# A change to a kernel

A Trainium2 kernel in Tile for eight cores. Each change is traced through the code before it is run; then its result is given, and at the end why.

## The reference

~~~python
import numpy as np
import jax
import jax.numpy as jnp
def _softmax(x, axis=-1):
    return jax.nn.softmax(x, axis=axis)
def _gelu(x):
    return jax.nn.gelu(x, approximate=True)
def _silu(x):
    return jax.nn.silu(x)
def _sigmoid(x):
    return jax.nn.sigmoid(x)
def _layernorm(x, axis=-1, eps=1e-5):
    m = jnp.mean(x, axis=axis, keepdims=True)
    v = jnp.var(x, axis=axis, keepdims=True)
    return (x - m) / jnp.sqrt(v + eps)
def _scatter_add(tgt, idx, src, axis=0):
    return tgt.at[idx].add(src)
def _segment_sum(src, seg, n):
    return jax.ops.segment_sum(src, seg, n)
kernel_name = 'mk_rec_standalone_d1_rec_0c4865'
def setup_float32(seed: int = 0):
    np.random.seed(seed)
    _w = jnp.asarray
    def _rec_inputs():
        import jax
        import jax.numpy as jnp
        _rk = jax.random.key(0)
        r_inputs = -0.000292821 + 1.00034 * jax.random.normal(jax.random.fold_in(_rk, 1), (4096, 32, 64), jnp.float32)
        return r_inputs
    r_inputs = _rec_inputs()
    def _L0_rec_setup():
        import jax, jax.numpy as jnp
        import numpy as np
        F = 32
        def _pair_indices(f):
            i_idx, j_idx = np.triu_indices(f, k=1)
            return (jnp.asarray(i_idx), jnp.asarray(j_idx))
        key = jax.random.key(0)
        k1, k2 = jax.random.split(key)
        B, D = (2048, 64)
        P = F * (F - 1) // 2
        inputs = jax.random.normal(k1, (B, F, D), dtype=jnp.float32)
        W = jax.random.normal(k2, (P, D, D), dtype=jnp.float32) * (1.0 / np.sqrt(D))
        return {'inputs': inputs, 'W': W}
    _L0_rec_all = _L0_rec_setup()
    _L0_rec_in = {k: v for k, v in _L0_rec_all.items() if k in ('W', )}
    del _L0_rec_all
    return {
        "r_inputs": r_inputs,
        "L0_rec_W": _L0_rec_in["W"],
    }
def reference_float32(r_inputs, L0_rec_W):
    import jax
    import jax.numpy as jnp
    def _L0_rec_ref(inputs, W):
        import jax, jax.numpy as jnp
        import numpy as np
        F = 32
        def _pair_indices(f):
            i_idx, j_idx = np.triu_indices(f, k=1)
            return (jnp.asarray(i_idx), jnp.asarray(j_idx))
        i_idx, j_idx = _pair_indices(F)
        vi = inputs[:, i_idx, :]
        vj = inputs[:, j_idx, :]
        vdotw = jnp.einsum('bpd,pde->bpe', vi, W)
        inter = vdotw * vj
        B = inputs.shape[0]
        return inter.reshape(B, -1)
    y = _L0_rec_ref(r_inputs, L0_rec_W)
    return y
def setup_inputs():
    return {k: jnp.asarray(v).astype(jnp.bfloat16) for k, v in setup_float32(0).items()}
def reference(**inputs):
    out = reference_float32(**{k: v.astype(jnp.float32) for k, v in inputs.items()})
    return jax.tree.map(lambda v: v.astype(jnp.bfloat16), out)
~~~

## The kernel

This version passes the check below.

~~~python
from concourse import bass, mybir, masks
from concourse.libnrt import ArmIdentity
from concourse.kernels.custom_comms.operand import get_peer_info
GROUPS = [list(range(8))]
F, D, B = 32, 64, 4096
NT = 4
P_PAIRS = F * (F - 1) // 2
NCH = 8
CU = P_PAIRS // NCH
CC = CU * D
def input_shard_spec():
    return {"r_inputs": (("core_a", "core_b", "hbm"), None, None)}
def off(i):
    return i * (2 * F - i - 1) // 2
def segments(p0, p1):
    res = []
    for i in range(F - 1):
        a, b = max(p0, off(i)), min(p1, off(i + 1))
        if a < b:
            res.append((i, a - off(i), b - off(i)))
    return res
def wbase(i):
    return sum(F - 1 - k for k in range(i % 2, i, 2)) * D
def kernel(tc, ins, outs):
    nc = tc.nc
    bf = mybir.dt.bfloat16
    f32 = mybir.dt.float32
    x, w, out = ins["r_inputs"], ins["L0_rec_W"], outs[0]
    xf = x.rearrange("b f d -> b (f d)")
    WC = sum(F - 1 - k for k in range(0, F, 2)) * D
    pid = nc.sync.partition_id()
    arms = [ArmIdentity(k, n=128) for k in range(128)]
    phys = {a.logical: a.pa for a in arms}
    with (
        tc.tile_pool(name="const", bufs=1) as cpool,
        tc.tile_pool(name="xp", bufs=NT) as xpool,
        tc.tile_pool(name="xt", bufs=2) as xtpool,
        tc.tile_pool(name="stg", bufs=3) as spool,
        tc.tile_pool(name="ps", bufs=2, space=bass.MemoryType.PSUM) as ppool,
    ):
        ident = cpool.tile([128, 128], bf, name="ident")
        masks.make_identity(nc, ident[:])
        W = cpool.tile([128, WC], bf, name="W")
        slots = [None] + [cpool.tile([128, CC], bf, name=f"slot{r}") for r in range(1, 8)]
        xts = []
        for t in range(NT):
            xt_ = xpool.tile([128, F * D], bf, name="x")
            nc.sync.dma_start(out=xt_[:], in_=xf[t * 128:(t + 1) * 128, :])
            xts.append(xt_)
            if t == 0:
                for i in range(F - 1):
                    n = F - 1 - i
                    h = (i % 2) * D
                    nc.scalar.dma_start(
                        out=W[h:h + D, wbase(i):wbase(i) + n * D].rearrange("d (p e) -> d p e", e=D),
                        in_=w[off(i):off(i) + n].rearrange("p d e -> d p e"))
        with tc.collective(replica_groups=GROUPS, shared_outs=[s[:] for s in slots[1:]], sems=9) as cc:
            credit, local = cc.sems[7], cc.sems[8]
            for t in range(NT):
                xb = xts[t]
                xT = xtpool.tile([128, 16 * 128], bf, name="xT")
                for g in range(2):
                    pt = ppool.tile([128, 2048], bf, name="pt", tag="ps")
                    for q in range(8):
                        c = g * 8 + q
                        nc.tensor.transpose(pt[:, q * 128:(q + 1) * 128], xb[:, c * 128:(c + 1) * 128], ident[:])
                    nc.scalar.copy(xT[:, g * 1024:(g + 1) * 1024], pt[:, 0:1024])
                for c in range(NCH):
                    k = t * NCH + c
                    stg = spool.tile([128, CC], bf, name="stg")
                    p0 = c * CU
                    for (i, j0, j1) in segments(p0, p0 + CU):
                        n = (j1 - j0) * D
                        h = (i % 2) * D
                        ps = ppool.tile([128, 2048], f32, name="ps", tag="ps")
                        for s in range(0, n, 512):
                            e = min(n, s + 512)
                            nc.tensor.matmul(
                                ps[:, s:e],
                                lhsT=xT[h:h + D, (i // 2) * 128:(i // 2 + 1) * 128],
                                rhs=W[h:h + D, wbase(i) + j0 * D + s: wbase(i) + j0 * D + e],
                                start=True, stop=True)
                        o = (off(i) + j0 - p0) * D
                        xo = (i + 1 + j0) * D
                        nc.vector.tensor_mul(stg[:, o:o + n], ps[:, 0:n], xb[:, xo:xo + n])
                    for arm in tc.SwitchCoreId([mybir.EngineType.Pool], n=128):
                        r = arm.logical % 8
                        chip = arm.logical - r
                        if r == 0:
                            for q in range(1, 8):
                                peer = get_peer_info(arm.pa, phys[chip + q])
                                if k > 0:
                                    m = peer.peer_dma_mask
                                    cc.remote_sem_update(credit, pid=peer.peer_pid, routing_id=peer.peer_routing_id,
                                                         dma_engine_mask=m & -m, release=[slots[q][:]], local_sem=local)
                            if k > 0:
                                cc.wait_inc(local, 7, block_collective=True)
                            for q in range(1, 8):
                                back = get_peer_info(phys[chip + q], arm.pa)
                                cc.wait_inc(cc.sems[q - 1], back.peer_dma_mask.bit_count(), acquire=[slots[q][:]])
                        else:
                            peer = get_peer_info(arm.pa, phys[chip])
                            if k > 0:
                                cc.wait_inc(credit, 1, block_collective=True)
                            cc.remote_dma(slots[r][:], stg[:], remote_sem=cc.sems[r - 1], pid=peer.peer_pid,
                                          routing_id=peer.peer_routing_id, dma_engine_mask=peer.peer_dma_mask, local_sem=local)
                            cc.wait_inc(local, peer.peer_dma_mask.bit_count(), acquire_for_writing=[stg[:]],
                                        block_collective=True)
                    cols = slice(c * CC, (c + 1) * CC)
                    for q in range(8):
                        src = stg if q == 0 else slots[q]
                        row = q * NT * 128 + t * 128
                        nc.sync.dma_start(out=out[row:row + 128, cols], in_=src[:], cond=(pid == 0))
~~~

## The check

Each version is built for the chip and then run in the instruction-level simulator with its race detector on. The run must end, and the outputs must be finite and agree with the reference within bounds. A version can fail by a data race, a semaphore race, a deadlock, NaN or inf, wrong values, a read of memory that it has not written, or a refusal by the build. The simulator fills memory that was never written with NaN and refuses most reads of bytes that still belong to an earlier tile. Tile gives a tile its slot at its first write; tiles of one tag take their slots in the order in which the code first writes them, while other ready work may be reordered; a deadlock over slots is found when the kernel is built.

## Change 1, to the kernel above

~~~diff
--- before.py
+++ after.py
@@ -8,8 +8,10 @@
 NCH = 8
 CU = P_PAIRS // NCH
 CC = CU * D
+CUTS = [0, 8, 32, CU]
+X_FROM = {5: 1, 2: 2, 3: 3}
 def input_shard_spec():
-    return {"r_inputs": (("core_a", "core_b", "hbm"), None, None)}
+    return {}
 def off(i):
     return i * (2 * F - i - 1) // 2
 def segments(p0, p1):
@@ -19,95 +21,170 @@
         if a < b:
             res.append((i, a - off(i), b - off(i)))
     return res
-def wbase(i):
-    return sum(F - 1 - k for k in range(i % 2, i, 2)) * D
+def w_layout():
+    lay, widths = [], []
+    for c in range(NCH):
+        at, pos = [0, 0], {}
+        for i, j0, j1 in segments(c * CU, (c + 1) * CU):
+            pos[i] = at[i % 2] - j0 * D
+            at[i % 2] += (j1 - j0) * D
+        lay.append(pos)
+        widths.append(at)
+    return lay, widths
 def kernel(tc, ins, outs):
     nc = tc.nc
     bf = mybir.dt.bfloat16
     f32 = mybir.dt.float32
+    POOL = mybir.EngineType.Pool
     x, w, out = ins["r_inputs"], ins["L0_rec_W"], outs[0]
     xf = x.rearrange("b f d -> b (f d)")
-    WC = sum(F - 1 - k for k in range(0, F, 2)) * D
+    lay, widths = w_layout()
     pid = nc.sync.partition_id()
-    arms = [ArmIdentity(k, n=128) for k in range(128)]
-    phys = {a.logical: a.pa for a in arms}
+    phys = {a.logical: a.pa for a in (ArmIdentity(k, n=128) for k in range(128))}
+    NSUB = len(CUTS) - 1
     with (
         tc.tile_pool(name="const", bufs=1) as cpool,
-        tc.tile_pool(name="xp", bufs=NT) as xpool,
         tc.tile_pool(name="xt", bufs=2) as xtpool,
         tc.tile_pool(name="stg", bufs=3) as spool,
         tc.tile_pool(name="ps", bufs=2, space=bass.MemoryType.PSUM) as ppool,
     ):
         ident = cpool.tile([128, 128], bf, name="ident")
-        masks.make_identity(nc, ident[:])
-        W = cpool.tile([128, WC], bf, name="W")
-        slots = [None] + [cpool.tile([128, CC], bf, name=f"slot{r}") for r in range(1, 8)]
-        xts = []
-        for t in range(NT):
-            xt_ = xpool.tile([128, F * D], bf, name="x")
-            nc.sync.dma_start(out=xt_[:], in_=xf[t * 128:(t + 1) * 128, :])
-            xts.append(xt_)
-            if t == 0:
-                for i in range(F - 1):
-                    n = F - 1 - i
+        W = [cpool.tile([128, max(widths[c])], bf, name=f"W{c}") for c in range(NCH)]
+        xts = [cpool.tile([128, F * D], bf, name=f"x{t}") for t in range(NT)]
+        xh = cpool.tile([128, F * D], bf, name="xh")
+        slots = cpool.tile([128, 7, CC], bf, name="slots")
+        shared = [slots[:]] + [W[c][:] for c in range(1, NCH)] + [xts[t][:] for t in range(1, NT)]
+        def load_w(c, p0, p1, cond=None):
+            for i, j0, j1 in segments(p0, p1):
+                h = (i % 2) * D
+                b = lay[c][i]
+                kw = {} if cond is None else {"cond": cond}
+                nc.scalar.dma_start(
+                    out=W[c][h:h + D, b + j0 * D:b + j1 * D].rearrange("d (p e) -> d p e", e=D),
+                    in_=w[off(i) + j0:off(i) + j1].rearrange("p d e -> d p e"), **kw)
+        with tc.collective(replica_groups=GROUPS, shared_outs=shared, sems=8 + 1 + (NSUB - 1) + (NCH - 1) + (NT - 1)) as cc:
+            arr = [None] + list(cc.sems[0:7])
+            credit, local = cc.sems[7], cc.sems[8]
+            sub_sem = list(cc.sems[9:9 + NSUB - 1])
+            w_sem = [None] + list(cc.sems[9 + NSUB - 1:9 + NSUB - 1 + NCH - 1])
+            x_sem = [None] + list(cc.sems[9 + NSUB - 1 + NCH - 1:])
+            masks.make_identity(nc, ident[:])
+            XA = (CUTS[1] + 1) * D
+            nc.sync.dma_start(out=xts[0][:, 0:XA], in_=xf[bass.ds(pid * (NT * 128), 128), 0:XA])
+            load_w(0, CUTS[0], CUTS[1])
+            nc.sync.dma_start(out=xts[0][:, XA:F * D], in_=xf[bass.ds(pid * (NT * 128), 128), XA:F * D])
+            for s in range(1, NSUB):
+                load_w(0, CUTS[s], CUTS[s + 1])
+            def transposes(t, xT, c0, c1, copy):
+                for g in range(c0, c1, 8):
+                    n = min(8, c1 - g)
+                    pt = ppool.tile([128, 2048], bf, name="pt", tag="ps")
+                    for q in range(n):
+                        c = g + q
+                        nc.tensor.transpose(pt[:, q * 128:(q + 1) * 128], xts[t][:, c * 128:(c + 1) * 128], ident[:])
+                    copy(xT[:, g * 128:(g + n) * 128], pt[:, 0:n * 128])
+            def compute(t, c, p0, p1, xT, stg):
+                for (i, j0, j1) in segments(p0, p1):
+                    n = (j1 - j0) * D
                     h = (i % 2) * D
-                    nc.scalar.dma_start(
-                        out=W[h:h + D, wbase(i):wbase(i) + n * D].rearrange("d (p e) -> d p e", e=D),
-                        in_=w[off(i):off(i) + n].rearrange("p d e -> d p e"))
-        with tc.collective(replica_groups=GROUPS, shared_outs=[s[:] for s in slots[1:]], sems=9) as cc:
-            credit, local = cc.sems[7], cc.sems[8]
+                    b = lay[c][i] + j0 * D
+                    ps = ppool.tile([128, 2048], f32, name="ps", tag="ps")
+                    for s in range(0, n, 512):
+                        e = min(n, s + 512)
+                        nc.tensor.matmul(ps[:, s:e], lhsT=xT[h:h + D, (i // 2) * 128:(i // 2 + 1) * 128],
+                                         rhs=W[c][h:h + D, b + s:b + e], start=True, stop=True)
+                    o = (off(i) + j0 - c * CU) * D
+                    xo = (i + 1 + j0) * D
+                    nc.vector.tensor_mul(stg[:, o:o + n], ps[:, 0:n], xts[t][:, xo:xo + n])
+            def send(peer, dst, src, sem):
+                cc.remote_dma(dst, src, remote_sem=sem, pid=peer.peer_pid, routing_id=peer.peer_routing_id,
+                              dma_engine_mask=peer.peer_dma_mask, local_sem=local)
+                cc.wait_inc(local, peer.peer_dma_mask.bit_count(), acquire_for_writing=[src], block_collective=True)
+            def core_arms():
+                for arm in tc.SwitchCoreId([POOL], n=128):
+                    r = arm.logical % 8
+                    chip = arm.logical - r
+                    peers = [get_peer_info(arm.pa, phys[chip + q]) for q in range(8)]
+                    back = [get_peer_info(phys[chip + q], arm.pa).peer_dma_mask.bit_count() for q in range(8)]
+                    yield r, peers, back
+            def store(src, row, c0, c1):
+                nc.sync.dma_start(out=out[row:row + 128, c0:c1], in_=src, cond=(pid == 0))
+            def store_all(t, c0, c1, s0):
+                rows = out.rearrange("(r t p) c -> p r t c", r=8, p=128)
+                nc.sync.dma_start(out=rows[:, 1:8, t, c0:c1], in_=slots[:, :, s0:s0 + c1 - c0], cond=(pid == 0))
+            def aux(k, r, peers, back):
+                for c in range(1, NCH):
+                    if max(c - 2, 0) != k:
+                        continue
+                    halves = [W[c][h * D:(h + 1) * D, 0:widths[c][h]] for h in range(2)]
+                    if r == 0:
+                        cc.wait_inc(w_sem[c], 2 * back[c], acquire=halves)
+                    elif r == c:
+                        for a in halves:
+                            send(peers[0], a, a, w_sem[c])
+                if k == 3:
+                    for q, t in X_FROM.items():
+                        if r == 0:
+                            cc.wait_inc(x_sem[t], back[q], acquire=[xts[t][:]])
+                        elif r == q:
+                            send(peers[0], xts[t][:], xh[:], x_sem[t])
+            pid_a = None
             for t in range(NT):
-                xb = xts[t]
                 xT = xtpool.tile([128, 16 * 128], bf, name="xT")
-                for g in range(2):
-                    pt = ppool.tile([128, 2048], bf, name="pt", tag="ps")
-                    for q in range(8):
-                        c = g * 8 + q
-                        nc.tensor.transpose(pt[:, q * 128:(q + 1) * 128], xb[:, c * 128:(c + 1) * 128], ident[:])
-                    nc.scalar.copy(xT[:, g * 1024:(g + 1) * 1024], pt[:, 0:1024])
+                if t == 0:
+                    transposes(t, xT, 0, 1, nc.vector.tensor_copy)
+                    transposes(t, xT, 1, 9, nc.scalar.copy)
+                    transposes(t, xT, 9, 16, nc.scalar.copy)
+                else:
+                    transposes(t, xT, 0, 16, nc.scalar.copy)
                 for c in range(NCH):
                     k = t * NCH + c
                     stg = spool.tile([128, CC], bf, name="stg")
-                    p0 = c * CU
-                    for (i, j0, j1) in segments(p0, p0 + CU):
-                        n = (j1 - j0) * D
-                        h = (i % 2) * D
-                        ps = ppool.tile([128, 2048], f32, name="ps", tag="ps")
-                        for s in range(0, n, 512):
-                            e = min(n, s + 512)
-                            nc.tensor.matmul(
-                                ps[:, s:e],
-                                lhsT=xT[h:h + D, (i // 2) * 128:(i // 2 + 1) * 128],
-                                rhs=W[h:h + D, wbase(i) + j0 * D + s: wbase(i) + j0 * D + e],
-                                start=True, stop=True)
-                        o = (off(i) + j0 - p0) * D
-                        xo = (i + 1 + j0) * D
-                        nc.vector.tensor_mul(stg[:, o:o + n], ps[:, 0:n], xb[:, xo:xo + n])
-                    for arm in tc.SwitchCoreId([mybir.EngineType.Pool], n=128):
-                        r = arm.logical % 8
-                        chip = arm.logical - r
+                    if k == 0:
+                        for s in range(NSUB):
+                            compute(t, c, CUTS[s], CUTS[s + 1], xT, stg)
+                            store(stg[:, CUTS[s] * D:CUTS[s + 1] * D], t * 128, CUTS[s] * D, CUTS[s + 1] * D)
+                        for s in range(NSUB):
+                            a, b = CUTS[s] * D, CUTS[s + 1] * D
+                            for r, peers, back in core_arms():
+                                sem = arr if s == NSUB - 1 else [sub_sem[s]] * 8
+                                if r == 0:
+                                    if s < NSUB - 1:
+                                        cc.wait_inc(sub_sem[s], sum(back[1:]), acquire=[slots[:, :, a:b]])
+                                    else:
+                                        for q in range(1, 8):
+                                            cc.wait_inc(arr[q], back[q], acquire=[slots[:, q - 1, a:b]])
+                                else:
+                                    send(peers[0], slots[:, r - 1, a:b], stg[:, a:b], sem[r])
+                                if s == NSUB - 1:
+                                    aux(k, r, peers, back)
+                            if s < NSUB - 1:
+                                store_all(t, a, b, a)
+                            else:
+                                for q in range(1, 8):
+                                    store(slots[:, q - 1, a:b], q * NT * 128 + t * 128, a, b)
+                        pid_a = nc.scalar.partition_id()
+                        for c2 in range(1, NCH):
+                            load_w(c2, c2 * CU, (c2 + 1) * CU, cond=(pid_a != 0))
+                        for t2 in range(1, NT):
+                            nc.scalar.dma_start(out=xts[t2][:], in_=xf[bass.ds(pid_a * (NT * 128) + t2 * 128, 128), :],
+                                                cond=(pid_a != 0))
+                        nc.scalar.dma_start(out=xh[:], in_=xf[bass.ds((pid_a % NT) * 128, 128), :], cond=(pid_a > 1))
+                        continue
+                    compute(t, c, c * CU, (c + 1) * CU, xT, stg)
+                    for r, peers, back in core_arms():
                         if r == 0:
                             for q in range(1, 8):
-                                peer = get_peer_info(arm.pa, phys[chip + q])
-                                if k > 0:
-                                    m = peer.peer_dma_mask
-                                    cc.remote_sem_update(credit, pid=peer.peer_pid, routing_id=peer.peer_routing_id,
-                                                         dma_engine_mask=m & -m, release=[slots[q][:]], local_sem=local)
-                            if k > 0:
-                                cc.wait_inc(local, 7, block_collective=True)
+                                m = peers[q].peer_dma_mask
+                                cc.remote_sem_update(credit, pid=peers[q].peer_pid, routing_id=peers[q].peer_routing_id,
+                                                     dma_engine_mask=m & -m, release=[slots[:, q - 1, :]], local_sem=local)
+                            cc.wait_inc(local, 7, block_collective=True)
                             for q in range(1, 8):
-                                back = get_peer_info(phys[chip + q], arm.pa)
-                                cc.wait_inc(cc.sems[q - 1], back.peer_dma_mask.bit_count(), acquire=[slots[q][:]])
+                                cc.wait_inc(arr[q], back[q], acquire=[slots[:, q - 1, :]])
                         else:
-                            peer = get_peer_info(arm.pa, phys[chip])
-                            if k > 0:
-                                cc.wait_inc(credit, 1, block_collective=True)
-                            cc.remote_dma(slots[r][:], stg[:], remote_sem=cc.sems[r - 1], pid=peer.peer_pid,
-                                          routing_id=peer.peer_routing_id, dma_engine_mask=peer.peer_dma_mask, local_sem=local)
-                            cc.wait_inc(local, peer.peer_dma_mask.bit_count(), acquire_for_writing=[stg[:]],
-                                        block_collective=True)
-                    cols = slice(c * CC, (c + 1) * CC)
-                    for q in range(8):
-                        src = stg if q == 0 else slots[q]
-                        row = q * NT * 128 + t * 128
-                        nc.sync.dma_start(out=out[row:row + 128, cols], in_=src[:], cond=(pid == 0))
+                            cc.wait_inc(credit, 1, block_collective=True)
+                            send(peers[0], slots[:, r - 1, :], stg[:], arr[r])
+                        aux(k, r, peers, back)
+                    store(stg[:], t * 128, c * CC, (c + 1) * CC)
+                    for q in range(1, 8):
+                        store(slots[:, q - 1, :], q * NT * 128 + t * 128, c * CC, (c + 1) * CC)
~~~

### Trace

1. The diff, hunk by hunk.
 - The shard spec becomes `{}`, so `x` is addressed whole, by `pid * 512`.
 - `wbase` gives way to `w_layout`: eight tiles W0..W7, packed per chunk.
 - The pool `xp` goes. x0..x3, `xh` and one `slots` tile [128, 7, 3968] sit in `const` with bufs=1.
 - `shared` holds slots, W1..W7 and x1..x3; there are 21 semaphores.
 - The load of W0 is split at `CUTS = [0, 8, 32, 62]`, and that of x0 once, at column `XA`.
 - Chunk k=0 is sent in three pieces. `aux` moves W halves and x tiles to core 0. Loads of W1..W7, x1..x3 and `xh` come in the k=0 branch under conditions on `pid_a`.
 - Later chunks keep the credit protocol with `slots[:, q - 1, :]`.

2. Do the new indices cover the batch? Core r starts at row 512r and its tile t at 512r + 128t. Core 7 with t=3 ends at 3584 + 384 + 128 = 4096. Core 0 writes rows `q * NT * 128 + t * 128`, the same mapping, so the missing shard spec is matched by the `bass.ds` offsets.

3. Does `w_layout` agree between load and matmul? For c=0 the segments are (0, 0..31), (1, 0..30), (2, 0..1). Even columns: i=0 at base 0, i=2 at base 31·64 = 1984, width 2048. Odd: base 0, width 1920. The load writes at `b + j0 * D`, and the matmul reads `lay[c][i] + j0 * D + s`. For c=1 (pairs 62..123), i=2 starts at j0=1, so its base is 0 − 64, and adding j0·D gives 0. The expressions match, and h selects the same partition half on both sides.

4. Is k=0 split correctly? The first piece is pairs 0..7, all i=0. It needs xT columns 0..127, from x0 columns 0..127, and x0 columns 64..575 for the multiply. XA = 9·64 = 576 covers both. `transposes(…, 0, 1)` takes one block, then 1..8 and 9..15; together all 16. The PSUM tag still has two slots of 8 KiB at most, 16 KiB in all.

5. Semaphore slices: arr takes 0..6, credit 7, local 8, sub 9..10, w 11..17, x 18..20. That is 21, as requested. `sem = … [sub_sem[s]] * 8` lets seven senders share one semaphore, and core 0 waits for `sum(back[1:])`, the total of all of them, so no smaller subset meets the wait. The last piece uses arr[q] with back[q], one sender each. Later chunks add to the same arr only after a credit, which follows the release of slots.

6. Which `aux` work falls on which k? The test is `if max(c - 2, 0) != k: continue`. For c=1, max(−1, 0) = 0; for c=2 also 0; c=3 gives 1; c=7 gives 5. So at k=0 both W1 and W2 are handled: core 1 runs `send(peers[0], a, a, w_sem[1])` on both halves of W1, and core 2 the same for W2. Who writes W1 on core 1 before that send?

7. Writers of W1, searched in program order. Before the loop, only `load_w(0, …)` is issued, all of it into `W[0]`. Inside the k=0 branch the order is: the compute and store loop; the arms loop, where `if s == NSUB - 1: aux(k, r, peers, back)` runs with k=0; then `pid_a = nc.scalar.partition_id()`; then `load_w(c2, c2 * CU, …, cond=(pid_a != 0))` for c2 = 1..7. The load of W1 is traced after the send that reads it.

8. Could scheduling bring the load ahead of the send? Dependencies follow the traced order. The send reads W1 and the later load writes it, a write after a read, so the load must follow the read. The send also carries `acquire_for_writing=[src]`, which makes a later writer of the source wait for local completion. No schedule that respects these puts the load first. On core 1 the first send of W1, and on core 2 of W2, reads bytes that nothing on that core has written.

9. Would the build stop this as a tile with no slot? On core 0's arm, `cc.wait_inc(w_sem[c], 2 * back[c], acquire=halves)` is an access that may stand as the first write to W1, and W1 is also in `shared`. Whether the builder objects to the read on another arm is not decided by the printed lines. At run time that acquire is in the arm for r=0 and fills nothing on core 1.

10. What happens to the data? Const has one slot per tile and no earlier tile's data is shown there, so the source bytes are the NaN fill. The remote write lands in core 0's W1. Core 0 skips its own load because `pid_a != 0` is false. At k=1 its matmul uses `W[1]` and every product of chunk 1 on core 0 becomes NaN, if the run survives the first read.

11. Remaining places. For c≥3 the sends are at k≥1, after the loads, so they are sound. The x transfers at k=3: core 5 loads rows (5 % 4)·128 = 128, t=1; cores 2 and 3 load 256 and 384. These match `X_FROM`, and the condition `pid_a > 1` covers 2, 3 and 5. Core 0 first reads x1 at k=8, after the k=3 acquire.

12. Does core 0 risk an overwrite of W[c] by an arriving write? It never reads W[c] before the matching acquire and its conditional loads are off, so the absence of a credit for these tiles costs nothing. Space: slots 55,552 bytes, stg 23,808, x tiles and `xh` 20,480, xT 8,192, and eight W tiles of at most 7,936 each; all far below the 208 KiB the Trainium skill gives as usable per partition.

13. Weighing. The layout, semaphores and credits hold. The certain fault is the order within k=0: W1 and W2 are sent on cores 1 and 2 before the loads that fill them, on every schedule. The first event should be that read of never-written memory. NaN in chunk 1 or 2 of core 0's product is the later symptom, and the alternative form in which the failure may be reported.

Verdict before the run: it reads memory that it has not written, or goes out of bounds (chance of passing: 5 in 100).

### Result

The version read memory that it had not written, or went out of bounds.

~~~text
concourse.bass_interp.WorkerFailure: Worker process crashed during simulation: 2 (exit code 1), 3 (exit code 1)
Worker 2 raised RuntimeError: Attempt to read data for sbuf tensor W1_110 (id: 8) accessed memory that's uninitialized
(The other workers' errors are in this exception's `raised`, and on stderr.)
~~~

## Trying a fix

Steps 6 and 7 found this fault. The message's `W1_110` is tile `W1`, whose first send, in `aux(0, …)`, precedes its load. Core 1 is likely Worker 2; Worker 3's crash would likely be core 2's `W2`, though its text is not printed.

~~~diff
--- before.py
+++ after.py
@@ -145,4 +145,11 @@
                             compute(t, c, CUTS[s], CUTS[s + 1], xT, stg)
                             store(stg[:, CUTS[s] * D:CUTS[s + 1] * D], t * 128, CUTS[s] * D, CUTS[s + 1] * D)
+                        pid_a = nc.scalar.partition_id()
+                        for c2 in range(1, NCH):
+                            load_w(c2, c2 * CU, (c2 + 1) * CU, cond=(pid_a != 0))
+                        for t2 in range(1, NT):
+                            nc.scalar.dma_start(out=xts[t2][:], in_=xf[bass.ds(pid_a * (NT * 128) + t2 * 128, 128), :],
+                                                cond=(pid_a != 0))
+                        nc.scalar.dma_start(out=xh[:], in_=xf[bass.ds((pid_a % NT) * 128, 128), :], cond=(pid_a > 1))
                         for s in range(NSUB):
                             a, b = CUTS[s] * D, CUTS[s + 1] * D
@@ -164,11 +171,4 @@
                                 for q in range(1, 8):
                                     store(slots[:, q - 1, a:b], q * NT * 128 + t * 128, a, b)
-                        pid_a = nc.scalar.partition_id()
-                        for c2 in range(1, NCH):
-                            load_w(c2, c2 * CU, (c2 + 1) * CU, cond=(pid_a != 0))
-                        for t2 in range(1, NT):
-                            nc.scalar.dma_start(out=xts[t2][:], in_=xf[bass.ds(pid_a * (NT * 128) + t2 * 128, 128), :],
-                                                cond=(pid_a != 0))
-                        nc.scalar.dma_start(out=xh[:], in_=xf[bass.ds((pid_a % NT) * 128, 128), :], cond=(pid_a > 1))
                         continue
                     compute(t, c, c * CU, (c + 1) * CU, xT, stg)
~~~

Every conditional load is now traced before `aux(0, …)`, so the sends of W1 and W2 wait for their bytes, and core 0 still acquires both before chunk 1. Tiles, bytes and the 21 semaphores stay the same. The open risk is a hidden fault: core 0's skipped loads beside the arriving writes, or `pid` and `arm.logical` numbering the cores differently, which would give wrong rows. Neither is shown by the printed lines, so passing is more likely than not. Chance of passing: 74 in 100.

The patched version passed the check.

The message and the pass together bear out that the load of W1 must be traced before `aux(0, …)`; for W2 the same follows from the code, since Worker 3's message is not printed. The patched version was not run on a chip. The patch cures the fault and keeps every part of the change. Moving the loads of W3..W7, x1..x3 and `xh` was not needed for this fault, and no run tested that part alone. The pass showed neither risk that the forecast named. The printed code shows no other place to mend.

## Why change 1 failed

The rule comes from Tile's dependency tracking: a read waits only for writes traced before it, so a send placed ahead of the load of its source has nothing to wait for. Before the change no core forwarded its weights: each loaded the one tile `W` before the loop, and all reads of it were traced later.

A chip would be harmed (not run): stale SBUF bytes would reach core 0, whose own load `cond=(pid_a != 0)` turns off, and its chunks 1 and 2 would be computed from them.

The trace in hindsight. The forecast before the first run was right. Step 7 decided it by listing every writer of W1 before the send, with step 6 supplying that c = 1 and c = 2 both fall on k = 0, and step 8 ruling out a schedule that brings the load forward. The patched version passed with only the place of the loads changed, which bears those steps out.

Step 9 rested on builder behaviour not printed; the result settles only that the build did not object, since the version built and failed in simulation. Step 10's NaN in core 0's products stayed hypothetical, because the read itself stopped the workers. Two crashed workers fit the two sending cores of steps 6 and 8.

To carry over. When a change forwards loaded data between cores, work out for each tile the first iteration that sends it, including a clamp such as `max(c - 2, 0)`, and check that the load is written earlier in program order than that send.
